# A change to a kernel

A Trainium2 kernel in Tile for eight cores. Each change is traced through the code before it is run; then its result is given, and at the end why.

## The inputs

From the reference program:

~~~python
kernel_name = 'mk_adj_resnorm_d2_adj_r2_051084'
~~~

The reference program's inputs, by name, type and shape, before any split over the cores:

~~~text
x: bfloat16 [128, 128, 512]
adj: bfloat16 [128, 128, 128]
L0_gnn_Wq: bfloat16 [512, 512]
L0_gnn_Wk: bfloat16 [512, 512]
L0_gnn_Wv: bfloat16 [512, 512]
L0_gnn_Wo: bfloat16 [512, 512]
L1_gnn_router_w: bfloat16 [512, 4]
L1_gnn_router_b: bfloat16 [4]
L1_gnn_expert_w: bfloat16 [4, 512, 512]
L1_gnn_bn_gamma: bfloat16 [4, 512]
L1_gnn_bn_beta: bfloat16 [4, 512]
~~~

## The kernel

This version passes the check below.

~~~python
from contextlib import nullcontext
from concourse import mybir
import concourse.bass as bass
from concourse.masks import make_identity
from concourse.libnrt import PhysicalAddress, logical_to_physical_core_id
from concourse.replica_groups import get_dma_mask_from_physical
F32 = mybir.dt.float32
BF = mybir.dt.bfloat16
I32 = mybir.dt.int32
ACT = mybir.ActivationFunctionType
OP = mybir.AluOpType
AX = mybir.AxisListType
NB = 16
G = 4
NH = 16
HD = 32
D = 512
N = 128
PIECES = (1,) * 16
SCALE = D ** -0.5
GROUPS = [list(range(8))]
def input_shard_spec():
    c = ("core_a", "core_b", "hbm")
    return {"x": (c, None, None), "adj": (c, None, None)}
def kernel(tc, ins, outs):
    nc = tc.nc
    x_d, adj_d, out_d = ins["x"], ins["adj"], outs[0]
    with tc.sbuf_pool(name="per", bufs=1) as per:
        x1 = [per.tile([128, D], BF, name=f"x1_{b}") for b in range(NB)]
        ob = [per.tile([128, D], BF, name=f"ob_{b}") for b in range(NB)]
        ident = per.tile([128, 128], BF, name="ident")
        make_identity(nc, ident[:])
        idx_i = per.tile([128, NB], I32, name="idx_i")
        stat_sb = per.tile([128, 37], F32, name="stat_sb")
        flag = per.tile([1, 1], I32, name="flag")
        gam = per.tile([128, 4, 4], BF, name="gam")
        bet = per.tile([128, 4, 4], BF, name="bet")
        gat = per.tile([128, 8, 37], F32, name="gat")
        eps = per.tile([128, 1], F32, name="eps")
        nc.gpsimd.memset(eps[:], 1e-5)
        nc.gpsimd.memset(stat_sb[:], 0.0)
        for safe in (False, True):
            if safe:
                rv = nc.values_load(flag[0:1, 0:1], min_val=0, max_val=1)
            with tc.If(rv != 0) if safe else nullcontext():
                phase1(tc, nc, ins, x1, ob, ident, idx_i, stat_sb, gam, bet, gat, safe)
                phase2(tc, nc, out_d, x1, ob, ident, idx_i, gam, bet, gat, eps, None if safe else flag)
def phase1(tc, nc, ins, x1, ob, ident, idx_i, stat_sb, gam, bet, gat, safe):
    x_d, adj_d = ins["x"], ins["adj"]
    with (
        tc.sbuf_pool(name="c1", bufs=1) as c1,
        tc.sbuf_pool(name="wk", bufs=2) as wk,
        tc.sbuf_pool(name="sm", bufs=4) as sm,
        tc.psum_pool(name="pw", bufs=7) as pw,
        tc.psum_pool(name="pst", bufs=1) as pst,
    ):
        xs = []
        adj = []
        wn = {}
        wT = {}
        for nm in ("Wq", "Wk", "Wv", "Wo"):
            wn[nm] = c1.tile([128, 4, D], BF, name=f"n{nm}")
            wT[nm] = c1.tile([128, 4, D], BF, name=f"t{nm}")
        ew = c1.tile([128, 4 * 4 * D], BF, name="ew")
        rw = c1.tile([128, 4, 4], BF, name="rw")
        rb = c1.tile([128, 4], BF, name="rb")
        io4 = c1.tile([128, G, 4], F32, name="io4")
        mhalf = c1.tile([128, 1], F32, name="mhalf")
        o128 = c1.tile([128, 1], BF, name="o128")
        ohall = c1.tile([128, NB, 4], BF, name="ohall")
        rbm = c1.tile([128, 4], BF, name="rbm")
        o1 = c1.tile([128, 128], BF, name="o1")
        vt = [c1.tile([128, NH, HD + 1], BF, name=f"v{i}") for i in range(4)]
        adj_all = c1.tile([128, NB, N], BF, name="adj_all")
        def load_x(g):
            t = c1.tile([128, G, D], BF, name=f"x_{g}")
            sl = slice(g * G, g * G + G)
            if g == 0:
                for i in range(G):
                    nc.sync.dma_start(out=t[:, i, :], in_=x_d[i])
            else:
                nc.sync.dma_start(out=t[:], in_=x_d[sl].rearrange("b n d -> n b d"))
            nc.sync.dma_start(out=adj_all[:, sl, :], in_=adj_d[sl].rearrange("b n m -> n b m"))
            for i in range(G):
                xs.append(t[:, i, :])
                adj.append(adj_all[:, g * G + i, :])
        def load_w(nm, eng):
            for c in range(4):
                eng.dma_start(out=wn[nm][:, c, :], in_=ins["L0_gnn_" + nm][c * 128:(c + 1) * 128, :])
        load_w("Wq", nc.scalar)
        load_x(0)
        load_w("Wk", nc.scalar)
        load_x(1)
        load_w("Wv", nc.scalar)
        load_w("Wo", nc.scalar)
        with nc.allow_non_contiguous_dma("small parameter loads"):
            nc.sync.dma_start(out=rw[:], in_=ins["L1_gnn_router_w"].rearrange("(c p) e -> p c e", p=128))
            nc.sync.dma_start(out=rb[:], in_=ins["L1_gnn_router_b"][:].partition_broadcast(128))
        load_x(2)
        load_x(3)
        for e in range(4):
            nc.sync.dma_start(out=ew[:, e * 2048:(e + 1) * 2048].rearrange("p (c k) -> p c k", c=4),
                              in_=ins["L1_gnn_expert_w"][e].rearrange("(c p) k -> p c k", p=128))
        with nc.allow_non_contiguous_dma("small parameter loads"):
            for e in range(4):
                nc.sync.dma_start(out=gam[:, e, :], in_=ins["L1_gnn_bn_gamma"][e].rearrange("(c p) -> p c", p=128))
                nc.sync.dma_start(out=bet[:, e, :], in_=ins["L1_gnn_bn_beta"][e].rearrange("(c p) -> p c", p=128))
        nc.gpsimd.memset(mhalf[:], -0.5)
        nc.gpsimd.memset(o128[:], 1.0 / 128)
        for v in vt:
            nc.gpsimd.memset(v[:, :, HD:HD + 1], 1.0)
        for g in range(G):
            for e in range(4):
                nc.gpsimd.memset(io4[:, g, e:e + 1], float(e - 4))
        nc.gpsimd.memset(o1[:], 1.0)
        nc.gpsimd.tensor_scalar(out=rbm[:], in0=rb[:], scalar1=1.0 / 128, scalar2=None, op0=OP.mult)
        def transpose_w(nm, oc):
            pt = pw.tile([128, 4, 128], BF, name="pt", tag="w")
            for ic in range(4):
                nc.tensor.transpose(pt[:, ic, :], wn[nm][:, oc, ic * 128:(ic + 1) * 128], ident[:])
            nc.vector.tensor_copy(wT[nm][:, :, oc * 128:(oc + 1) * 128], pt[:])
        st = pst.tile([128, 4, 2, 4], F32, name="st")
        aT = c1.tile([128, NB, N], BF, name="aT")
        rsall = c1.tile([128, NB, NH], F32, name="rsall")
        E = c1.tile([128, NB, N], BF, name="E")
        xaT, qT, kT, pt_, ot_, zT_ = {}, {}, {}, {}, {}, {}
        def xT(b):
            g, i = divmod(b, G)
            if i == 0:
                xaT[g] = wk.tile([128, 4, G * N], BF, name="xaT", bufs=3)
            pt = pw.tile([128, 4, N], BF, name="pt", tag="w")
            for c in range(4):
                nc.tensor.transpose(pt[:, c, :], xs[b][:, c * 128:(c + 1) * 128], ident[:])
            nc.vector.tensor_copy(xaT[g][:, :, i * N:(i + 1) * N], pt[:])
        def adjT(g):
            sl = slice(g * G, g * G + G)
            pt = pw.tile([128, G, N], BF, name="pt", tag="w")
            for i in range(G):
                nc.tensor.transpose(pt[:, i, :], adj[g * G + i], ident[:])
            nc.vector.tensor_copy(aT[:, sl, :], pt[:])
            nc.scalar.activation(E[:, sl, :], aT[:, sl, :], ACT.Exp, scale=2.0)
        def qk(g, c, which):
            dst, nm = ((qT, "Wq"), (kT, "Wk"))[which]
            if c == 0:
                dst[g] = wk.tile([128, 4, G * N], BF, name="qT" if which == 0 else "kT")
            pp = pw.tile([128, D], F32, name="pp", tag="w")
            for k in range(4):
                nc.tensor.matmul(pp[:], wT[nm][:, k, c * 128:(c + 1) * 128], xaT[g][:, k, :], start=(k == 0), stop=(k == 3))
            nc.scalar.copy(dst[g][:, c, :], pp[:])
        def vproj(b):
            g, i = divmod(b, G)
            v = vt[b % 4]
            pv = pw.tile([128, D], F32, name="pv", tag="w")
            for k in range(4):
                nc.tensor.matmul(pv[:], xaT[g][:, k, i * N:(i + 1) * N], wT["Wv"][:, k, :], start=(k == 0), stop=(k == 3))
            nc.scalar.copy(v[:, :, 0:HD], pv[:].rearrange("p (h d) -> p h d", h=NH))
        def scores(b):
            g, i = divmod(b, G)
            sl = slice(i * N, (i + 1) * N)
            s4 = [pw.tile([128, 4, N], F32, name=f"s{j}", tag="w") for j in range(4)]
            for c in range(4):
                for j in range(4):
                    pr = slice(32 * j, 32 * j + 32)
                    nc.tensor.matmul(s4[j][:, c, :], kT[g][pr, c, sl], qT[g][pr, c, sl], start=True, stop=True, skip_group_check=True)
            p = pt_[b] = wk.tile([128, NH, N], BF, name="p", bufs=3)
            for j in range(4):
                nc.scalar.activation(p[:, j * 4:j * 4 + 4, :], s4[j][:], ACT.Exp, scale=SCALE)
            for half in range(2):
                hs = slice(half * 8, half * 8 + 8)
                nc.vector.tensor_tensor(out=p[:, hs, :], in0=p[:, hs, :], in1=E[:, b, :].unsqueeze(1).to_broadcast([128, 8, N]), op=OP.mult)
        def pv(b):
            p, v = pt_[b], vt[b % 4]
            ot = ot_[b] = wk.tile([128, NH, HD], BF, name="ot")
            for hf in range(2):
                o = pw.tile([128, 8, HD + 1], F32, name="o", tag="w")
                for q in range(8):
                    h = hf * 8 + q
                    nc.tensor.matmul(o[:, q, :], p[:, (h % 4) * 4 + h // 4, :], v[:, h, :], start=True, stop=True, skip_group_check=True)
                rs = rsall[:, b, hf * 8:hf * 8 + 8].unsqueeze(2)
                nc.vector.reciprocal(rs, o[:, :, HD:HD + 1])
                nc.vector.tensor_tensor(out=ot[:, hf * 8:hf * 8 + 8, :], in0=o[:, :, 0:HD], in1=rs.to_broadcast([128, 8, HD]), op=OP.mult)
        def oTr(b):
            otf = ot_[b][:].rearrange("p h d -> p (h d)")
            po = pw.tile([128, 4, N], BF, name="po", tag="w")
            for c in range(4):
                nc.tensor.transpose(po[:, c, :], otf[:, c * 128:(c + 1) * 128], ident[:])
            oT = ot_[b] = wk.tile([128, 4, N], BF, name="oT")
            nc.vector.tensor_copy(oT[:], po[:])
        def wo_ln(b, act=False, pe_res=False):
            oT = ot_[b]
            pa = pw.tile([128, D], F32, name="pa", tag="w")
            if pe_res:
                nc.tensor.matmul(pa[:], ident[:], xs[b], start=True, stop=False)
            for c in range(4):
                nc.tensor.matmul(pa[:], oT[:, c, :], wT["Wo"][:, c, :], start=(c == 0 and not pe_res), stop=(c == 3))
            if pe_res:
                h_ = pa
            else:
                h_ = wk.tile([128, D], F32, name="h_")
                nc.vector.tensor_tensor(out=h_[:], in0=pa[:], in1=xs[b], op=OP.add)
            bs = sm.tile([128, 6], F32, name="bs")
            nc.vector.bn_stats(bs[:], h_[:])
            mv = sm.tile([128, 2], F32, name="mv")
            nc.vector.bn_aggr(mv[:], bs[:])
            ve = sm.tile([128, 1], F32, name="ve")
            nc.gpsimd.tensor_scalar(out=ve[:], in0=mv[:, 1:2], scalar1=1e-5, scalar2=None, op0=OP.add)
            rstd = sm.tile([128, 1], F32, name="rstd")
            nc.gpsimd.tensor_tensor(out=rstd[:], in0=ve[:], in1=mhalf[:], op=OP.pow)
            if act:
                nm = sm.tile([128, 1], F32, name="nm")
                nc.vector.tensor_scalar(out=nm[:], in0=mv[:, 0:1], scalar1=rstd[:], scalar2=-1.0, op0=OP.mult, op1=OP.mult)
                nc.scalar.activation(x1[b][:], h_[:], ACT.Identity, scale=rstd[:], bias=nm[:])
            else:
                nc.vector.tensor_scalar(out=x1[b][:], in0=h_[:], scalar1=mv[:, 0:1], scalar2=rstd[:], op0=OP.subtract, op1=OP.mult)
        def attn_safe(b):
            g, i = divmod(b, G)
            sl = slice(i * N, (i + 1) * N)
            v = vt[b % 4]
            ot = ot_[b] = wk.tile([128, NH, HD], BF, name="ot")
            a2 = wk.tile([128, N], F32, name="a2", bufs=1)
            nc.vector.tensor_scalar(out=a2[:], in0=adj[b], scalar1=2.0, scalar2=None, op0=OP.mult)
            for j in range(4):
                s4 = pw.tile([128, 4, N], F32, name="s4", tag="w")
                pr = slice(32 * j, 32 * j + 32)
                for c in range(4):
                    nc.tensor.matmul(s4[:, c, :], qT[g][pr, c, sl], kT[g][pr, c, sl], start=True, stop=True, skip_group_check=True)
                lg = wk.tile([128, 4, N], F32, name="lg", bufs=1)
                nc.vector.scalar_tensor_tensor(out=lg[:], in0=s4[:], scalar=SCALE, in1=a2[:].unsqueeze(1).to_broadcast([128, 4, N]),
                                               op0=OP.mult, op1=OP.add)
                mx = sm.tile([128, 4, 1], F32, name="mx_s")
                mn = sm.tile([128, 4, 1], F32, name="mn_s")
                nc.vector.tensor_reduce(out=mx[:], in_=lg[:], axis=AX.X, op=OP.max)
                nc.vector.tensor_reduce(out=mn[:], in_=lg[:], axis=AX.X, op=OP.min)
                nc.vector.tensor_tensor(out=lg[:], in0=lg[:], in1=mx[:].to_broadcast([128, 4, N]), op=OP.subtract)
                nc.vector.tensor_tensor(out=mx[:], in0=mx[:], in1=mn[:], op=OP.subtract)
                nz = sm.tile([128, 4, 1], F32, name="nz_s")
                nc.vector.tensor_scalar(out=nz[:], in0=mn[:], scalar1=0.0, scalar2=None, op0=OP.not_equal)
                nc.vector.tensor_scalar(out=mx[:], in0=mx[:], scalar1=0.0, scalar2=None, op0=OP.not_equal)
                nc.vector.tensor_tensor(out=nz[:], in0=nz[:], in1=mx[:], op=OP.max)
                pe_ = wk.tile([128, 4, N], BF, name="pe_", bufs=1)
                nc.scalar.activation(pe_[:], lg[:], ACT.Exp)
                sr = sm.tile([128, 4, 1], F32, name="sr_s")
                nc.vector.tensor_reduce(out=sr[:], in_=pe_[:], axis=AX.X, op=OP.add)
                nc.vector.reciprocal(sr[:], sr[:])
                nc.vector.tensor_tensor(out=sr[:], in0=sr[:], in1=nz[:], op=OP.mult)
                pT = pw.tile([128, 4, N], BF, name="pT", tag="w")
                for c in range(4):
                    nc.tensor.transpose(pT[:, c, :], pe_[:, c, :], ident[:])
                ps = wk.tile([128, 4, N], BF, name="ps", bufs=1)
                nc.vector.tensor_copy(ps[:], pT[:])
                o = pw.tile([128, 4, HD + 1], F32, name="o_s", tag="w")
                for c in range(4):
                    nc.tensor.matmul(o[:, c, :], ps[:, c, :], v[:, c * 4 + j, :], start=True, stop=True, skip_group_check=True)
                nc.vector.tensor_tensor(out=ot[:].rearrange("p (c j) d -> p j c d", j=4)[:, j], in0=o[:, :, 0:HD], in1=sr[:].to_broadcast([128, 4, HD]), op=OP.mult)
        def guard():
            bad = c1.tile([128, 2, NB * NH], F32, name="bad")
            rf = rsall[:].rearrange("p b h -> p (b h)")
            lo, hi = (1 - 1e-5) / 128, (1 + 1e-5) / 128
            nc.gpsimd.tensor_scalar(out=bad[:, 0, :], in0=rf, scalar1=2.0 ** -100, scalar2=2.0 ** 30, op0=OP.max, op1=OP.min)
            nc.gpsimd.tensor_scalar(out=bad[:, 1, :], in0=rf, scalar1=lo, scalar2=hi, op0=OP.max, op1=OP.min)
            nc.vector.tensor_tensor(out=bad[:, 0, :], in0=bad[:, 0, :], in1=rf, op=OP.not_equal)
            nc.vector.tensor_tensor(out=bad[:, 1, :], in0=bad[:, 1, :], in1=rf, op=OP.is_equal)
            b2 = sm.tile([128, 2], F32, name="b2")
            nc.vector.tensor_reduce(out=b2[:, 0:1], in_=bad[:], axis=AX.XY, op=OP.add)
            nc.vector.tensor_reduce(out=b2[:, 1:2], in_=amx[:], axis=AX.X, op=OP.max)
            nc.vector.tensor_scalar(out=b2[:, 1:2], in0=b2[:, 1:2], scalar1=13.5, scalar2=None, op0=OP.is_gt)
            nc.vector.tensor_tensor(out=b2[:, 0:1], in0=b2[:, 0:1], in1=b2[:, 1:2], op=OP.add)
            pf = pw.tile([1, 1], F32, name="pf", tag="w")
            nc.tensor.matmul(pf[:], b2[:, 0:1], o1f[:, 0:1], start=True, stop=True)
            nc.vector.tensor_copy(stat_sb[0:1, 36:37], pf[:])
        amx = c1.tile([128, NB // G], F32, name="amx")
        o1f = c1.tile([128, 128], F32, name="o1f")
        nc.gpsimd.memset(o1f[:], 1.0)
        def guard_E(g):
            nc.vector.tensor_reduce(out=amx[:, g:g + 1], in_=aT[:, g * G:g * G + G, :].rearrange("p b n -> p (b n)"),
                                    axis=AX.X, op=OP.max, apply_absolute_value=True)
        R = 2
        pr_, xh_ = {}, {}
        def rA(b0):
            pr = pr_[b0] = pw.tile([128, R, 8], F32, name="pr", tag="w")
            for i in range(R):
                for c in range(4):
                    nc.tensor.matmul(pr[:, i, c:c + 1], x1[b0 + i][:, c * 128:(c + 1) * 128], o128[:], start=True, stop=True, skip_group_check=True)
            pd = sm.tile([128, R, 4, 4], F32, name="pd")
            nc.vector.tensor_tensor(out=pd[:], in0=pr[:, :, 0:4].unsqueeze(2).to_broadcast([128, R, 4, 4]),
                                    in1=rw[:].rearrange("p c e -> p e c").unsqueeze(1).to_broadcast([128, R, 4, 4]), op=OP.mult)
            ps = xh_[b0] = sm.tile([128, R, 4], F32, name="ps")
            nc.vector.tensor_reduce(out=ps[:], in_=pd[:], axis=AX.X, op=OP.add)
        def rB(b0):
            pr = pr_[b0]
            nc.tensor.matmul(pr[:, :, 4:8], o1[:], rbm[:].unsqueeze(1).to_broadcast([128, R, 4]), start=True, stop=False, skip_group_check=True)
            nc.tensor.matmul(pr[:, :, 4:8], o1f[:], xh_[b0][:], start=False, stop=True, skip_group_check=True)
            sl = slice(b0, b0 + R)
            mx = sm.tile([128, R, 1], F32, name="mx")
            nc.vector.tensor_reduce(out=mx[:], in_=pr[:, :, 4:8], axis=AX.X, op=OP.max)
            eq = sm.tile([128, R, 4], F32, name="eq")
            nc.vector.tensor_tensor(out=eq[:], in0=pr[:, :, 4:8], in1=mx[:].to_broadcast([128, R, 4]), op=OP.is_ge)
            nc.vector.tensor_tensor(out=eq[:], in0=eq[:], in1=io4[:, 0:R, :], op=OP.mult)
            am = sm.tile([128, R, 1], F32, name="am")
            nc.vector.tensor_reduce(out=am[:], in_=eq[:], axis=AX.X, op=OP.min)
            nc.vector.tensor_scalar(out=idx_i[:, sl], in0=am[:].rearrange("p g o -> p (g o)"), scalar1=4.0, scalar2=3.0, op0=OP.add, op1=OP.min)
            nc.vector.tensor_tensor(out=ohall[:, sl, :], in0=io4[:, 0:R, :], in1=am[:].to_broadcast([128, R, 4]), op=OP.is_equal)
        def router(b0):
            rA(b0)
            rB(b0)
        def zt(b):
            pz = pw.tile([128, 4, N], F32, name="pz", tag="w")
            for c in range(4):
                nc.tensor.matmul(pz[:, c, :], x1[b][:, c * 128:(c + 1) * 128], aT[:, b, :], start=True, stop=True, skip_group_check=True)
            zT_[b] = wk.tile([128, 4, N], BF, name="zT", bufs=13)
            nc.scalar.copy(zT_[b][:], pz[:])
        def moe(b):
            ev = nc.tensor.value_load(idx_i[0:1, b:b + 1], min_val=0, max_val=3)
            pu = pw.tile([128, D], F32, name="pu", tag="w")
            for c in range(4):
                nc.tensor.matmul(pu[:], zT_[b][:, c, :], ew[:, bass.ds(ev * 2048 + c * 512, 512)], start=(c == 0), stop=(c == 3))
            sq = sq_[b] = wk.tile([128, D], BF, name="sq", bufs=7)
            if b < NB - 3:
                nc.scalar.copy(ob[b][:], pu[:])
                nc.scalar.activation(sq[:], ob[b][:], ACT.Square)
            else:
                nc.vector.tensor_copy(ob[b][:], pu[:])
                nc.scalar.activation(sq[:], pu[:], ACT.Square)
        sq_ = {}
        zero = c1.tile([128, 32], BF, name="zero")
        nc.gpsimd.memset(zero[:], 0.0)
        def stats(b):
            if b == 0:
                nc.tensor.matmul(st[:].rearrange("p c t e -> p (c t e)"), ident[:], zero[:], start=True, stop=False, skip_group_check=True)
            for q, src in enumerate((ob[b], sq_[b])):
                for c in range(4):
                    nc.tensor.matmul(st[:, c, q, :], src[:, c * 128:(c + 1) * 128], ohall[:, b, :], start=False, stop=(b == NB - 1),
                                     skip_group_check=True)
        def finish():
            nc.vector.tensor_reduce(out=stat_sb[:, 32:36], in_=ohall[:].rearrange("p b e -> p e b"), axis=AX.X, op=OP.add)
            nc.vector.tensor_copy(stat_sb[:, 0:32].rearrange("p (c t e) -> p c t e", c=4, t=2), st[:])
        def safe_order():
            for nm in ("Wq", "Wk", "Wv", "Wo"):
                for c in range(4):
                    transpose_w(nm, c)
            for g in range(NB // G):
                adjT(g)
                for i in range(G):
                    xT(g * G + i)
                for c in range(4):
                    qk(g, c, 0)
                    qk(g, c, 1)
                for b in range(g * G, g * G + G):
                    vproj(b)
                    attn_safe(b)
                    oTr(b)
                    wo_ln(b)
                    if b % R == R - 1:
                        router(b - R + 1)
                        for a in range(b - R + 1, b + 1):
                            zt(a)
                            moe(a)
                            stats(a)
        def warm(n):
            wz = c1.tile([128, D], BF, name="wz")
            nc.vector.memset(wz[:], 0.0)
            pd = pw.tile([128, D], F32, name="pd", tag="w")
            for _ in range(n):
                nc.tensor.matmul(pd[:], wz[:, 0:128], wz[:], start=True, stop=True, skip_group_check=True)
        def on(f, b, *a):
            if 0 <= b < NB:
                f(b, *a)
        def fast_order():
            warm(8)
            for c in range(4):
                xT(c)
                transpose_w("Wq", c)
            for c in range(4):
                qk(0, c, 0)
                transpose_w("Wk", c)
            for c in range(4):
                qk(0, c, 1)
                transpose_w("Wv", c)
            adjT(0)
            vproj(0)
            for c in range(4):
                transpose_w("Wo", c)
            for b in range(G, 2 * G):
                xT(b)
            LZ, LM = 3, 12
            for t in range(NB - 1):
                g, i = divmod(t, G)
                scores(t)
                if t < NB - G:
                    qk(g + 1, i, 0)
                else:
                    moe(t - LM)
                on(wo_ln, t - 2, t - 2 >= 10)
                on(pv, t - 1)
                on(vproj, t + 1)
                on(xT, t + 2 * G)
                if t < NB - G:
                    qk(g + 1, i, 1)
                if t >= LZ and (t - LZ) % R == R - 1:
                    router(t - LZ - R + 1)
                on(oTr, t - 1)
                if i == 2 and g < 3:
                    adjT(g + 1)
                on(zt, t - LZ)
                on(stats, t - LM - 1)
                if i == 3:
                    guard_E(g)
            scores(15)
            moe(3)
            wo_ln(13, True)
            stats(2)
            pv(14)
            moe(4)
            stats(3)
            oTr(14)
            pv(15)
            zt(12)
            moe(5)
            stats(4)
            guard_E(3)
            wo_ln(14, True, True)
            oTr(15)
            rA(12)
            zt(13)
            moe(6)
            stats(5)
            wo_ln(15, True, True)
            rB(12)
            for b in range(7, 9):
                moe(b)
                stats(b - 1)
            zt(14)
            guard()
            for b in range(9, 11):
                moe(b)
                stats(b - 1)
            rA(14)
            zt(15)
            moe(11)
            stats(10)
            rB(14)
            for b in range(12, 16):
                moe(b)
                stats(b - 1)
            stats(15)
        (safe_order if safe else fast_order)()
        with tc.collective(replica_groups=GROUPS, shared_outs=[gat[:]], sems=1, alternate_barrier_sems=safe) as cc:
            finish()
            inc = cc.remote_dma_broadcast_einops(gat[:], stat_sb[:], remote_sem=cc.sems[0], repeat="R p f -> S p R f")
            cc.wait_inc(cc.sems[0], inc, acquire=[gat[:]])
def phase2(tc, nc, out_d, x1, ob, ident, idx_i, gam, bet, gat, eps, flag):
    with (
        tc.sbuf_pool(name="c2", bufs=1) as c2,
        tc.sbuf_pool(name="land", bufs=1) as lp,
        tc.sbuf_pool(name="w2", bufs=3) as w2,
        tc.psum_pool(name="p2", bufs=1) as p2,
    ):
        land = [lp.tile([128, 7, w, D], BF, name=f"land{j}") for j, w in enumerate(PIECES)]
        evs = [None if b < 2 else nc.vector.value_load(idx_i[0:1, b:b + 1], min_val=0, max_val=3) for b in range(NB)]
        sums = c2.tile([128, 37], F32, name="sums")
        nc.vector.tensor_reduce(out=sums[:], in_=gat[:].rearrange("p r f -> p f r"), axis=AX.X, op=OP.add)
        rc = c2.tile([128, 4], F32, name="rc")
        nc.vector.tensor_scalar(out=rc[:], in0=sums[:, 32:36], scalar1=float(N), scalar2=1.0, op0=OP.mult, op1=OP.max)
        nc.vector.reciprocal(rc[:], rc[:])
        m_ = c2.tile([128, 4, 2, 4], F32, name="m_")
        nc.vector.tensor_tensor(out=m_[:].rearrange("p c t e -> p (c t) e"), in0=sums[:, 0:32].rearrange("p (q e) -> p q e", e=4), in1=rc[:].unsqueeze(1).to_broadcast([128, 8, 4]), op=OP.mult)
        var = c2.tile([128, 4, 4], F32, name="var")
        nc.vector.tensor_tensor(out=var[:], in0=m_[:, :, 0], in1=m_[:, :, 0], op=OP.mult)
        nc.vector.tensor_tensor(out=var[:], in0=m_[:, :, 1], in1=var[:], op=OP.subtract)
        sd = c2.tile([128, 4, 4], F32, name="sd")
        nc.scalar.activation(sd[:], var[:], ACT.Sqrt, bias=eps[:])
        nc.vector.reciprocal(sd[:], sd[:])
        A = c2.tile([128, 4, 4], BF, name="A")
        Bt = c2.tile([128, 4, 4], F32, name="Bt")
        Bb = c2.tile([128, 4, 4], BF, name="Bb")
        nc.vector.tensor_tensor(out=A[:], in0=sd[:], in1=gam[:].rearrange("p e c -> p c e"), op=OP.mult)
        nc.vector.tensor_tensor(out=Bt[:], in0=m_[:, :, 0], in1=A[:], op=OP.mult)
        nc.vector.tensor_tensor(out=Bb[:], in0=bet[:].rearrange("p e c -> p c e"), in1=Bt[:], op=OP.subtract)
        first = []
        for b in range(2):
            ev = nc.tensor.value_load(idx_i[0:1, b:b + 1], min_val=0, max_val=3)
            for src in (A, Bb):
                pt = p2.tile([128, D], F32, name="pt", tag="t", bufs=8)
                for c in range(4):
                    nc.tensor.matmul(pt[:, c * 128:(c + 1) * 128], src[:, c, bass.ds(ev, 1)].to_broadcast([128, 128]), ident[:],
                                     start=True, stop=True, skip_group_check=True)
                first.append(pt)
        if flag is not None:
            nc.vector.tensor_scalar(out=flag[:], in0=sums[0:1, 36:37], scalar1=0.0, scalar2=None, op0=OP.not_equal)
        res = [w2.tile([128, w, D], BF, name=f"res{j}", bufs=1) for j, w in enumerate(PIECES)]
        slot = [(j, i) for j, w in enumerate(PIECES) for i in range(w)]
        def finish_batch(b):
            t = w2.tile([128, D], BF, name="t") if b >= 2 else w2.tile([128, D], BF, name="t0", bufs=1)
            nc.vector.tensor_tensor(out=t[:], in0=ob[b][:], in1=tabs[0][:, bass.ds(evs[b] * D, D)] if b >= 2 else first[2 * b][:], op=OP.mult)
            nc.vector.tensor_tensor(out=t[:], in0=t[:], in1=tabs[1][:, bass.ds(evs[b] * D, D)] if b >= 2 else first[2 * b + 1][:], op=OP.add)
            r = w2.tile([128, D], BF, name="r")
            if b < 2:
                nc.vector.scalar_tensor_tensor(out=r[:], in0=t[:], scalar=0.0, in1=x1[b][:], op0=OP.max, op1=OP.add)
            else:
                y = w2.tile([128, D], BF, name="y")
                nc.scalar.activation(y[:], t[:], ACT.Relu)
                nc.vector.tensor_tensor(out=r[:], in0=y[:], in1=x1[b][:], op=OP.add)
            bs = w2.tile([128, 6], F32, name="bs")
            nc.vector.bn_stats(bs[:], r[:])
            mv = w2.tile([128, 2], F32, name="mv")
            nc.vector.bn_aggr(mv[:], bs[:])
            s2 = w2.tile([128, 1], F32, name="s2")
            nc.scalar.activation(s2[:], mv[:, 1:2], ACT.Sqrt, bias=eps[:])
            nc.vector.reciprocal(s2[:], s2[:])
            j, i = slot[b]
            nc.vector.tensor_scalar(out=res[j][:, i, :], in0=r[:], scalar1=mv[:, 0:1], scalar2=s2[:], op0=OP.subtract, op1=OP.mult)
        tabs = []
        finish_batch(0)
        for q, src in enumerate((A, Bb)):
            tab = c2.tile([128, 4 * D], BF, name=f"tab{q}")
            for e in range(4):
                pt = p2.tile([128, D], F32, name="pt", tag="t", bufs=8)
                for c in range(4):
                    nc.tensor.matmul(pt[:, c * 128:(c + 1) * 128], src[:, c, e:e + 1].to_broadcast([128, 128]), ident[:],
                                     start=True, stop=True, skip_group_check=True)
                nc.scalar.copy(tab[:, e * D:(e + 1) * D], pt[:])
            tabs.append(tab)
        for b in range(1, NB):
            finish_batch(b)
        n_p = len(PIECES)
        with tc.collective(replica_groups=GROUPS, shared_outs=[l[:] for l in land], sems=n_p) as cc:
            for arm in tc.SwitchCoreId([mybir.EngineType.Pool, mybir.EngineType.SP], n=256):
                rank = arm.logical % 8
                base = arm.logical - rank
                if rank == 0:
                    cc.wait_entry_barrier(synchronizes=[l[:] for l in land])
                    b0 = 0
                    for j, w in enumerate(PIECES):
                        tot = 0
                        for r_ in range(1, 8):
                            sp = logical_to_physical_core_id(base + r_, arm.node_id_4)
                            tot += bin(get_dma_mask_from_physical(sp, arm.pa.phys)).count("1")
                        cc.wait_inc(cc.sems[j], tot, acquire=[land[j][:]])
                        nc.sync.dma_start(out=out_d[b0:b0 + w].rearrange("b n d -> n b d"), in_=res[j][:])
                        assert w == 1
                        nc.sync.dma_start(out=out_d[:].rearrange("(r b) n d -> n r b d", b=NB)[:, 1:8, b0, :], in_=land[j][:, :, 0, :])
                        b0 += w
                else:
                    t_ = PhysicalAddress.from_phys(logical_to_physical_core_id(base, arm.node_id_4), arm.node_id_4)
                    mask = get_dma_mask_from_physical(arm.pa.phys, t_.phys)
                    for j in range(n_p):
                        cc.remote_dma(land[j][:, rank - 1], res[j][:], remote_sem=cc.sems[j], pid=t_.pnc,
                                      routing_id=t_.rid, dma_engine_mask=mask)
~~~

## The check

Each version is built for the chip and then run in the instruction-level simulator with its race detector on. The run must end, and the outputs must be finite and agree with the reference within bounds. A version can fail by a data race, a semaphore race, a deadlock, NaN or inf, wrong values, a read of memory that it has not written, or a refusal by the build. The simulator fills memory that was never written with NaN and refuses most reads of bytes that still belong to an earlier tile. Tile gives a tile its slot at its first write; tiles of one tag take their slots in the order in which the code first writes them, while other ready work may be reordered; a deadlock over slots is found when the kernel is built.

## Change 1, to the kernel above

~~~diff
--- before.py
+++ after.py
@@ -389,35 +389,37 @@
                 if t < NB - G:
                     qk(g + 1, i, 0)
                 else:
-                    moe(t - LM)
+                    zt(t - LZ)
+                    on(stats, t - LM - 1)
                 on(wo_ln, t - 2, t - 2 >= 10)
                 on(pv, t - 1)
                 on(vproj, t + 1)
                 on(xT, t + 2 * G)
                 if t < NB - G:
                     qk(g + 1, i, 1)
+                else:
+                    moe(t - LM)
                 if t >= LZ and (t - LZ) % R == R - 1:
                     router(t - LZ - R + 1)
-                on(oTr, t - 1)
                 if i == 2 and g < 3:
                     adjT(g + 1)
-                on(zt, t - LZ)
-                on(stats, t - LM - 1)
-                if i == 3:
+                if t < NB - G:
+                    on(zt, t - LZ)
+                on(oTr, t - 1)
+                if i == 3 or t == 13:
                     guard_E(g)
             scores(15)
+            zt(12)
+            stats(2)
+            wo_ln(13, True)
+            pv(14)
             moe(3)
-            wo_ln(13, True)
-            stats(2)
-            pv(14)
             moe(4)
             stats(3)
             oTr(14)
             pv(15)
-            zt(12)
             moe(5)
             stats(4)
-            guard_E(3)
             wo_ln(14, True, True)
             oTr(15)
             rA(12)
~~~

### Trace

1. The diff, hunk by hunk.
 - At `t >= 12` the branch that held `moe(t - LM)` now issues `zt(t - LZ)` and `on(stats, t - LM - 1)`. These touch `x1`, `aT`, `zT`, `ob`, `sq`, `ohall`, `st`, and tag `w` for `pz`.
 - `moe(t - LM)` moves after `on(xT, ...)`, in an `else`. It touches `idx_i`, `pu` (tag `w`), `ob`, `sq`.
 - `on(oTr, t - 1)` moves below `adjT` and `zt`; it touches `po` (tag `w`), `ot_`, `oT`.
 - `zt` at the loop's end now runs only for `t < 12`; the late `stats` call goes.
 - `guard_E(g)` also runs at t=13 (`aT`, `amx`), and the tail's `guard_E(3)` is deleted.
 - In the tail `zt(12)` and `stats(2)` come straight after `scores(15)`, and `moe(3)` follows `pv(14)`.

2. Is every `zt` still issued once? For t=0..11, `on(zt, t - LZ)` gives b=-3..8, so 0..8 are issued. t=12, 13, 14 give 9, 10, 11. The tail gives 12, and the untouched lines give 13, 14, 15. All sixteen appear once.

3. Does the earlier `zt` read an `x1` that is not yet written? `wo_ln(t - 2)` writes `x1[t-2]`. At t=12, `zt(9)` needs `wo_ln(9)`, traced at t=11. At t=13, `zt(10)` needs `wo_ln(10)`, at t=12. At t=14, `zt(11)` needs `wo_ln(11)`, at t=13. The tail's `zt(12)` needs `wo_ln(12)`, at t=14. Each writer precedes its reader, so Tile records the RAW edge. `aT[:, 12:16]` comes from `adjT(3)`, called at t=10 (i=2, g=2), before all group-3 reads.

4. Do the `zT` slots suffice? `bufs=13`: `zt(0)` to `zt(12)` fill slots 0..12, and `zt(12)` may be written before `moe(3)` without reuse. `zt(13)` takes slot 0, whose reader `moe(0)` was issued at t=12. `zt(14)` and `zt(15)` need `moe(1)` and `moe(2)`, at t=13 and 14. No slot waits for a later instruction.

5. Does `stats` run before its `moe`? At t=12, `on(stats, -1)` does nothing. At t=13, `stats(0)` reads `ob[0]` and `sq_[0]`, made by `moe(0)` at t=12. At t=14, `stats(1)` follows `moe(1)` from t=13. In the tail, `stats(2)` follows `moe(2)` from t=14; `stats(3)` follows `moe(3)` and `moe(4)`. The dictionary key exists each time. `stats(0)` is still the first to issue the `start=True` matmul that covers all 32 columns of `st`, and `st` has its own pool. The PSUM page of the Trainium skill says a `first_mm` matmul clears its bank on the written quadrants; no later matmul into `st` sets it, so the sums keep accumulating. `sq` has seven buffers, and no more than two are live here.

6. Does `moe(t - LM)` have its index? `moe(0)` loads `idx_i[0:1, 0:1]`, from `router(0)` at t=4; `moe(1)` uses the same call; `moe(2)` and `moe(3)` use `router(2)` at t=6. `ew` and `zT_[0..3]` are older than their `moe` calls too.

7. Does moving `oTr` break the attention chain? At t=14: `wo_ln(12)` reads `oT` 12 made at t=13, `pv(13)` writes `ot` 13, then `router(10)`, then `oTr(13)`. `ot_[13]` becomes `oT` before the tail's `wo_ln(13, True)`. `ot` and `oT` each have two buffers; `oT` 13 reuses the slot of `oT` 11, read by `wo_ln(11)` at t=13. `router(10)` reads `x1[10]` and `x1[11]`, both written by then.

8. Can the seven `w` slots now deadlock? `pz`, `pu`, `po` and `pp` are each filled by TensorE and then drained by an issued copy that needs no later TensorE work. Only `pr` stays open across calls: `router` closes it at once inside the loop, and the split `rA(12)`/`rB(12)` and `rA(14)`/`rB(14)` spans have the same calls as before. `scores` takes four slots whose exps wait on `p`: `p` 15 reuses the slot of `p` 12, read by `pv(12)` at t=13. No cycle forms.

9. Is `amx` complete? `i == 3` gives t=3, 7, 11, so columns 0, 1, 2; t=13 gives g=3, column 3. `guard()` reads all four much later. Column 3 is written once, after `adjT(3)`.

10. Tail: `rA(12)` reads `x1[12]` and `x1[13]`, and `wo_ln(13, True)` stands before it. `safe_order` and the collectives are untouched, and no allocation grows. The riskiest new access is `zt(12)` directly after `scores(15)`; `wo_ln(12)` at t=14 and the thirteenth `zT` slot close it. A pass is forecast, with the slot order left as the small residual risk.

Verdict before the run: it passes the check (chance of passing: 95 in 100).

### Result

The version passed the check.

## Why change 1 passed

A near version read memory that it had not written, or went out of bounds:

~~~text
concourse.bass_interp.WorkerFailure: Worker process crashed during simulation: 1 (exit code 1), 2 (exit code 1), 3 (exit code 1), 4 (exit code 1), 5 (exit code 1), 6 (exit code 1), 7 (exit code 1), 8 (exit code 1)
Worker 1 raised RuntimeError: Attempt to read data for sbuf tensor amx_253 (id: 75) accessed memory that's partially uninitialized
(The other workers' errors are in this exception's `raised`, and on stderr.)
~~~

From that version to this one:

~~~diff
--- before.py
+++ after.py
@@ -407,5 +407,5 @@
                     on(zt, t - LZ)
                 on(oTr, t - 1)
-                if i == 3:
+                if i == 3 or t == 13:
                     guard_E(g)
             scores(15)
~~~

The place most easily broken is `amx`. `guard()` reduces `amx[:]`, all four columns (`NB // G`), and each column is written only by `guard_E(g)`. The loop is `range(NB - 1)`, so t stops at 14, and `i == 3` holds only at t=3, 7 and 11, for columns 0, 1 and 2. The original supplied column 3 with `guard_E(3)` in the tail, which this change deletes. The line `if i == 3 or t == 13:` replaces it: at t=13, g is 3, and `aT[:, 12:16, :]` has been filled by `adjT(3)` at t=10. Column 3 is therefore written once, before `guard()`.

The near version differs only in having `if i == 3:`. Its message names `amx_253` as "partially uninitialized", which fits three of four columns written. The rule, that never-written memory may as a rule not be read, comes from the stated check and that message.

The other moved calls keep their producers first. `wo_ln(12)` at t=14 precedes `zt(12)`. The thirteen `zT` buffers hold `zt(0)` to `zt(12)`, and `moe(0)` at t=12 frees the slot that `zt(13)` takes. `moe(2)` at t=14 precedes `stats(2)`. Neither version was run on a chip.

The trace in hindsight. The forecast was right. Step 9 decided it: i == 3 gives t=3, 7 and 11, and t=13 gives g=3, so all four columns of `amx` are written before `guard()`. Recounting confirms the rest: zt(0) to zt(15) once each; `router(0)` at t=4 and `router(2)` at t=6; at most two live `sq` tiles of seven. Step 10 names `zt(12)` as the riskiest access, while the near run shows that the `amx` column was the fragile one; step 9 had already closed it. The pass settles the slot-order doubt left in step 10 for this build.

To carry over. When a change deletes a per-group call from the tail and moves it into a loop condition, list the trips on which the condition holds and check that every column the later whole-tile read covers is written.
